# A change to a kernel

A Trainium2 kernel in raw Bass. Each change is traced through the code before it is run; then its result is given, and at the end why.

## The inputs

From the reference program:

~~~python
kernel_name = 'mk_macaron_d1_jaxref_r8_edc369'
_drawn_inputs = setup_inputs
def setup_inputs(seed: int=0):
    np.random.seed(seed)
    _w = jnp.asarray
    def _L0_attn_setup():
        import jax, jax.numpy as jnp
        import numpy as np
        D_MODEL = 128
        NUM_HEADS = 16
        B, S = (1, 512)
        key = jax.random.key(seed)
        kx, kq, kk, kv, ko = jax.random.split(key, 5)
        std = (1.0 / D_MODEL) ** 0.5
        def trunc(k):
            return std * jax.random.truncated_normal(k, -3.0, 3.0, (D_MODEL, D_MODEL), dtype=jnp.float32)
        return {'x': jax.random.normal(kx, (B, S, D_MODEL), dtype=jnp.float32), 'W_Q': trunc(kq), 'W_K': trunc(kk), 'W_V': trunc(kv), 'W_O': trunc(ko)}
    _L0_attn_in = _L0_attn_setup()
    def _L0_ffn_setup():
        import jax, jax.numpy as jnp
        import numpy as np
        NUM_EXPERTS = 8
        TOP_K = 2
        def _swiglu(x, w1, w2, w3):
            return jax.nn.silu(x @ w1) * (x @ w3) @ w2
        key = jax.random.key(seed)
        ks = jax.random.split(key, 9)
        B, S, D, H, E = (1, 128, 128, 128, NUM_EXPERTS)
        std = 0.02
        return {'x': jax.random.normal(ks[0], (B, S, D), jnp.float32), 'router_w': jax.random.normal(ks[1], (D, E), jnp.float32) * std, 'expert_bias': jnp.zeros((E,), jnp.float32), 'w1': jax.random.normal(ks[2], (E, D, H), jnp.float32) * std, 'w2': jax.random.normal(ks[3], (E, H, D), jnp.float32) * std, 'w3': jax.random.normal(ks[4], (E, D, H), jnp.float32) * std, 'sw1': jax.random.normal(ks[5], (D, H), jnp.float32) * std, 'sw2': jax.random.normal(ks[6], (H, D), jnp.float32) * std, 'sw3': jax.random.normal(ks[7], (D, H), jnp.float32) * std}
    _L0_ffn_in = _L0_ffn_setup()
    _d = {'L0_attn_x': _L0_attn_in['x'], 'L0_attn_W_Q': _L0_attn_in['W_Q'], 'L0_attn_W_K': _L0_attn_in['W_K'], 'L0_attn_W_V': _L0_attn_in['W_V'], 'L0_attn_W_O': _L0_attn_in['W_O'], 'L0_ffn_router_w': _L0_ffn_in['router_w'], 'L0_ffn_expert_bias': _L0_ffn_in['expert_bias'], 'L0_ffn_w1': _L0_ffn_in['w1'], 'L0_ffn_w2': _L0_ffn_in['w2'], 'L0_ffn_w3': _L0_ffn_in['w3'], 'L0_ffn_sw1': _L0_ffn_in['sw1'], 'L0_ffn_sw2': _L0_ffn_in['sw2'], 'L0_ffn_sw3': _L0_ffn_in['sw3']}
    _x0 = _d['L0_attn_x']
    _d['L0_attn_x'] = jax.random.normal(jax.random.fold_in(jax.random.key(seed), 1), (32, 256, 128), dtype=_x0.dtype)
    del _x0
    return _d
def setup_inputs(seed=0):
    import zlib
    import numpy as np
    out = dict(_drawn_inputs(seed))
    spreads = {'L0_ffn_expert_bias': (0.0, 0.8)}
    factors = {'L0_ffn_router_w': 8.0,
     'L0_ffn_w1': 8.0,
     'L0_ffn_w2': 8.0,
     'L0_ffn_w3': 8.0,
     'L0_ffn_sw1': 8.0,
     'L0_ffn_sw2': 8.0,
     'L0_ffn_sw3': 8.0}
    for name, (base, spread) in spreads.items():
        noise = np.random.default_rng([zlib.crc32(name.encode()), seed]).standard_normal(out[name].shape)
        drawn = base * np.exp(spread * noise) if base else spread * noise
        out[name] = jnp.asarray(drawn.astype(out[name].dtype))
    for name, factor in factors.items():
        out[name] = (out[name] * factor).astype(out[name].dtype)
    return out
~~~

## The kernel

This version passes the check below. Parts that the changes do not touch are left out, as marked.

~~~python
from contextlib import ExitStack
import concourse.bass as bass
from concourse import mybir
ALU = mybir.AluOpType
ACT = mybir.ActivationFunctionType
AX = mybir.AxisListType
F32 = mybir.dt.float32
F16 = mybir.dt.float16
BF16 = mybir.dt.bfloat16
P = 128
SEQ = 256
TILES = 4
CHUNK = TILES * P
CHUNKS = 32 * SEQ // CHUNK
# ... lines 15 to 18 left out
HEADS = 16
HEAD = P // HEADS
GROUPS = 4
ROWS = P // GROUPS
MAX_ROW = 3 * HEAD
OUT_ROWS = ROWS // 2
SCALE = float(HEAD) ** -0.5
UNITS = 4
# ... lines 27 to 37 left out
    return isinstance(c, int) and c == 0
def exists(c):
    return not isinstance(c, int) or 0 <= c < CHUNKS
def wait_count(eng, sem, value):
# ... lines 42 to 48 stand in the diff
def norm_stats(dve, nc, c, rows, buf, step, scaled, tiles=range(TILES)):
    if tiles[0] == 0:
        wait_count(dve, scaled, c)
    for t in tiles:
        nc.vector.bn_stats(buf["stats"][:, t, :], rows(t)).then_inc(step, 1)
# ... lines 54 to 58 left out
def norm_root(pool, nc, c, buf, step, rooted):
# ... lines 60 to 62 left out
    nc.gpsimd.tensor_tensor(buf["rstd"][:, :], buf["var_eps"][:, :], buf["power"][:, :], ALU.pow).then_inc(rooted, 1)
def norm_shift(pool, nc, n, c, buf, rooted, shifted):
    pool.wait_ge(rooted, 2 * c + 2)
    nc.gpsimd.tensor_tensor(buf["mean_root"][:, :], buf["moments"][:, :, 0], buf["rstd"][:, :],
                            ALU.mult).then_inc(shifted, 1)
    pool.wait_ge(shifted, 2 * n + 1)
    nc.gpsimd.tensor_scalar(buf["shift"][:, :], buf["mean_root"][:, :], -1.0, None, ALU.mult).then_inc(shifted, 1)
def norm_scale(dve, nc, c, rows, buf, rooted, scaled, tiles=range(TILES)):
    dve.wait_ge(rooted, 2 * c + 2)
    for t in tiles:
        last = nc.vector.tensor_scalar(buf["xn"][:, t, :], rows(t), buf["moments"][:, t, 0:1],
                                       buf["rstd"][:, t:t + 1], ALU.subtract, ALU.mult)
    if t == TILES - 1:
        last.then_inc(scaled, 1)
WEIGHTS = ("w1", "w3", "w2", "router", "attn")
class WeightPreparation:
    def __init__(self, nc, ctx, consts, w, ffn, attn, bias, router):
        def sb(name, shape, dt):
            return ctx.enter_context(nc.sbuf_tensor(name, shape, dt))
        def sem(name):
            return ctx.enter_context(nc.semaphore(name))
        self.nc, self.consts, self.w = nc, consts, w
# ... lines 85 to 89 left out
        self.loaded = {n: sem(f"{n}_loaded") for n in WEIGHTS}
        self.hi_done = {n: sem(f"{n}_hi_done") for n in WEIGHTS}
        self.lo_done = {n: sem(f"{n}_lo_done") for n in WEIGHTS}
        self.bias_loaded, self.zeroed, self.ident_done = sem("bias_loaded"), sem("zeroed"), sem("ident_done")
        self.pool_tables, self.dve_tables, self.attn_turned = sem("pool_tables"), sem("dve_tables"), sem("attn_turned")
    def view(self, name):
        return self.raw[name][:, :] if name == "router" else self.raw[name][:, :, :]
    def part(self, name, which):
        t = self.w[f"{name}_{which}"]
        return t[:, :] if name == "router" else t[:, :, :]
    def load(self, sp):
        for n in ("w1", "w3", "w2"):
# ... lines 102 to 104 left out
            if n == "w1":
                sp.dma_start(self.raw["router"][:, :], self.router).then_inc(self.loaded["router"], DMA)
                sp.dma_start(self.consts["bias"][:, :],
                             self.bias.rearrange("(a e) -> a e", a=1).to_broadcast([P, EXPERTS])
# ... lines 109 to 113 left out
    def pool_consts(self, pool):
        nc, consts = self.nc, self.consts
# ... lines 116 to 121 left out
        nc.gpsimd.memset(consts["eps"][:, :], LN_EPS).then_inc(self.pool_tables, 1)
        nc.gpsimd.memset(consts["power"][:, :], -0.5).then_inc(self.pool_tables, 1)
        for e in range(EXPERTS):
            nc.gpsimd.memset(consts["order"][:, e:e + 1], float(EXPERTS - e)).then_inc(self.pool_tables, 1)
    def wait_pool_tables(self, eng):
        eng.wait_ge(self.pool_tables, 3 + EXPERTS)
    def dve_consts(self, dve):
        nc, consts = self.nc, self.consts
        dve.wait_ge(self.ident_done, 1)
        ident = consts["ident"]
        nc.vector.tensor_copy(consts["ident16"][:, :], ident[:, :]).then_inc(self.dve_tables, 1)
        nc.vector.tensor_copy(consts["ident_b"][:, :], ident[:, :]).then_inc(self.dve_tables, 1)
    def wait_dve_tables(self, eng):
        eng.wait_ge(self.dve_tables, 2)
    def turn_attn(self, pe, bank):
        pe.wait_ge(self.loaded["attn"], self.loads("attn"))
        for i in range(len(self.attn)):
            last = self.nc.tensor.transpose(bank[:, i * P:(i + 1) * P], self.raw["attn"][:, i, :],
                                            self.consts["ident"][:, :])
        last.then_inc(self.attn_turned, 1)
    def high(self, act, name, bank=None):
        if name == "attn":
            act.wait_ge(self.attn_turned, 1)
            src = bank[:, :].rearrange("p (i n) -> p i n", n=P)
        else:
            act.wait_ge(self.loaded[name], self.loads(name))
            src = self.view(name)
        self.nc.scalar.activation(self.part(name, "hi"), src, ACT.Copy).then_inc(self.hi_done[name], 1)
    def low(self, eng, engine, name, bank=None):
        eng.wait_ge(self.hi_done[name], 1)
        src = bank[:, :].rearrange("p (i n) -> p i n", n=P) if name == "attn" else self.view(name)
        engine.tensor_tensor(self.part(name, "lo"), src, self.part(name, "hi"),
                             ALU.subtract).then_inc(self.lo_done[name], 1)
    def wait_split(self, eng, name):
        eng.wait_ge(self.lo_done[name], 1)
def ffn_phase(nc, x, consts, w, norms, phase, x_dram, out, gates_dram, prepare=None):
    with ExitStack() as ctx:
        def sb(name, shape, dt):
            return ctx.enter_context(nc.sbuf_tensor(f"{name}_{phase}", shape, dt))
        def bank(name):
            return ctx.enter_context(nc.psum_tensor(f"{name}_{phase}", [P, CHUNK], F32))
        def sem(name):
            return ctx.enter_context(nc.semaphore(f"{name}_{phase}"))
        ident = consts["ident"]
# ... lines 166 to 191 left out
        x_loaded = [sem(f"x_loaded{s}") for s in range(2)]
        gate_loaded = [sem(f"gate_loaded{e}") for e in range(EXPERTS)]
        xt_done, xhi_done, xlo_done = (sem(n) for n in ("xt_done", "xhi_done", "xlo_done"))
        logits_done, gate_step, silu_z_done, gate_tp_done, rows_done, rows_stored = (
            sem(n) for n in ("logits_done", "gate_step", "silu_z_done", "gate_tp_done", "rows_done", "rows_stored"))
        a_done, b_done, silu_done, prod_done, h_done = (
            sem(n) for n in ("a_done", "b_done", "silu_done", "prod_done", "h_done"))
        hhi_done, hlo_done, w2_done, x_added, stored = (
            sem(n) for n in ("hhi_done", "hlo_done", "w2_done", "x_added", "stored"))
        shifted = sem("shifted")
# ... lines 202 to 205 left out
        def _(sp):
            def load_x(c):
                src = x_dram.rearrange("(c p) d -> p c d", p=P)
                wait_count(sp, x_loaded[c % 2], c // 2 * DMA)
                sp.dma_start(x[:, c * TILES:(c + 1) * TILES, :],
                             src[:, c * TILES:(c + 1) * TILES, :]).then_inc(x_loaded[c % 2], DMA)
            def spread_gates(c):
# ... lines 213 to 216 left out
                for e in range(EXPERTS):
                    wait_count(sp, gate_loaded[e], c * DMA)
                    row = gates_dram[c % 2][e * TILES:(e + 1) * TILES, :].rearrange("(a t) n -> a (t n)", a=1)
                    sp.dma_start(gate_wide[c % 2][:, e, :], row.to_broadcast([P, CHUNK])).then_inc(gate_loaded[e], DMA)
            def store(c):
                dst = out.rearrange("(c p) d -> p c d", p=P)
# ... lines 223 to 241 left out
        def _(dve):
# ... lines 243 to 251 left out
            def split_x(c):
                dve.wait_ge(xhi_done, c + 1 - made)
                nc.vector.tensor_tensor(xt_lo[turned(c)][:, :], turn_bank[:, :], xt_hi[turned(c)][:, :],
                                        ALU.subtract).then_inc(xlo_done, 1)
            def gates(c, first, last):
# ... lines 257 to 261 left out
                for step in range(first, last):
# ... lines 263 to 270 left out
                    elif step == 1:
                        done = nc.vector.scalar_tensor_tensor(z, logits, -1.0, wide(top["peak"]), ALU.add, ALU.subtract)
                    elif step == 2:
                        done = nc.vector.tensor_tensor(below, z, g["silu_z"], ALU.subtract)
                    elif step == 3:
                        done = nc.vector.reciprocal(below, below)
                    elif step == 4:
                        done = nc.vector.tensor_tensor(g["expd"], g["silu_z"], below, ALU.mult)
# ... lines 279 to 282 left out
                    elif step == 7:
                        done = nc.vector.tensor_tensor(g["score"], g["expd"], wide(top["inverse"]), ALU.mult)
                    elif step == 8:
                        done = nc.vector.tensor_tensor(g["biased"], g["score"], bias, ALU.add)
                    elif step == 9:
                        done = nc.vector.tensor_reduce(top["best1"][:, :], g["biased"], AX.X, ALU.max)
                    elif step == 10:
                        done = nc.vector.tensor_tensor(g["hit"], g["biased"], wide(top["best1"]), ALU.is_equal)
                    elif step == 11:
                        done = nc.vector.tensor_tensor(g["rank"], g["hit"], order, ALU.mult)
                    elif step == 12:
                        done = nc.vector.tensor_reduce(top["who1"][:, :], g["rank"], AX.X, ALU.max)
                    elif step == 13:
                        done = nc.vector.tensor_tensor(first_hit, g["rank"], wide(top["who1"]), ALU.is_equal)
                    elif step == 14:
                        done = nc.vector.scalar_tensor_tensor(g["rest"], first_hit, -FAR, g["biased"],
# ... lines 299 to 301 left out
                    elif step == 16:
                        done = nc.vector.tensor_tensor(g["hit"], g["rest"], wide(top["best2"]), ALU.is_equal)
                    elif step == 17:
                        done = nc.vector.tensor_tensor(g["rank"], g["hit"], order, ALU.mult)
                    elif step == 18:
                        done = nc.vector.tensor_reduce(top["who2"][:, :], g["rank"], AX.X, ALU.max)
                    elif step == 19:
                        done = nc.vector.tensor_tensor(g["second"], g["rank"], wide(top["who2"]), ALU.is_equal)
                    elif step == 20:
                        done = nc.vector.tensor_tensor(chosen, g["second"], first_hit, ALU.add)
                    else:
                        wait_count(dve, gate_tp_done, c)
                        done = nc.vector.tensor_tensor(gate[:, :, :].rearrange("p e t -> p t e"), g["score"], chosen,
                                                       ALU.mult)
                    done.then_inc(gate_step, 1)
            def beside(c, e, place):
                at = GATE_PLACES_FIRST if c == 0 else GATE_PLACES
                if c + 1 < CHUNKS:
                    gates(c + 1, at[2 * e + place], at[2 * e + place + 1])
                if c + 2 < CHUNKS and (e, place) in GATES_BEGIN:
                    gates(c + 2, *GATES_BEGIN[e, place])
            def swiglu(c, e):
                n, k = c * STEPS + e, (c + e) % 2
                dve.wait_ge(silu_done, n + 1)
                if e == 0:
# ... lines 327 to 329 left out
                    nc.vector.tensor_tensor(h[e % 3][:, :], silu_shared[:, :], b_bank[k][:, :],
                                            ALU.mult).then_inc(h_done, 1)
# ... lines 332 to 335 left out
                nc.vector.tensor_tensor(prod[k][:, :], a_bank[k][:, :], gate_wide[c % 2][:, e - 1, :],
                                        ALU.mult).then_inc(prod_done, 1)
# ... lines 338 to 342 left out
                nc.vector.tensor_tensor(h[e % 3][:, :], prod[k][:, :], b_bank[k][:, :], ALU.mult).then_inc(h_done, 1)
            def residual(c):
                dve.wait_ge(w2_done, (c + 1) * STEPS)
                rows = x[:, c * TILES:(c + 1) * TILES, :]
                nc.vector.scalar_tensor_tensor(rows, y_bank[c % 2][:, :].rearrange("p (t d) -> p t d", d=P), 0.5, rows,
                                               ALU.mult, ALU.add).then_inc(x_added, 1)
            def chunk(c):
                for e in range(STEPS):
# ... lines 351 to 356 left out
                        residual(c - 1)
                    if e in (4, 5) and has_norm(c + 3):
                        stats(c + 3, range(2 * e - 8, 2 * e - 6))
# ... lines 360 to 365 stand in the diff
                norm(0)
            if prepare:
                prepare.low(dve, nc.vector, "router")
# ... lines 369 to 377 left out
            gates(0, 0, GATE_STEPS)
            split_x(1)
            if prepare:
# ... lines 381 to 388 stand in the diff
            def turn_x(c):
                pe.wait_ge(ln_done, norm0 + c + 1)
                wait_count(pe, xlo_done, c - made)
                if c > 1:
                    pe.wait_ge(rows_done, max(c - 1, 2))
                for t in range(TILES):
                    last = nc.tensor.transpose(turn_bank[:, t * P:(t + 1) * P], xn[:, t, :], ident[:, :])
                last.then_inc(xt_done, 1)
            def router(c):
# ... lines 398 to 400 left out
                for t in range(TILES):
                    tile = slice(t * P, (t + 1) * P)
                    hi, lo = xt_hi[turned(c)], xt_lo[turned(c)]
                    pairs = ((hi, w["router_hi"]), (hi, w["router_lo"]), (lo, w["router_hi"]))
                    for i, (xs, ws) in enumerate(pairs):
                        last = nc.tensor.matmul(logits[:, t, :], xs[:, tile], ws[:, :], start=(i == 0), stop=(i == 2))
                last.then_inc(logits_done, 1)
            def turn_gates(c):
# ... lines 409 to 411 left out
                nc.tensor.transpose(gate_tp, gate[:, :, :].rearrange("p e t -> p (e t)"),
                                    ident[:, :]).then_inc(gate_tp_done, 1)
# ... lines 414 to 419 left out
            def up(c, e):
# ... lines 421 to 424 left out
                for dst, name, done in ((a_bank, "w1", a_done), (b_bank, "w3", b_done)):
# ... lines 426 to 431 left out
                    pairs = ((w[name + "_hi"], xt_hi), (w[name + "_lo"], xt_hi), (w[name + "_hi"], xt_lo))
                    for i, (ws, xs) in enumerate(pairs):
                        last = nc.tensor.matmul(dst[k][:, :], ws[:, e, :], xs[s][:, :], start=(i == 0), stop=(i == 2))
                    last.then_inc(done, 1)
            def down(c, e):
# ... lines 437 to 445 left out
                for t in range(TILES):
                    tile = slice(t * P, (t + 1) * P)
                    for i, (hs, ws) in enumerate(pairs):
                        last = nc.tensor.matmul(y[:, tile], hs[k][:, tile], ws[:, e, :],
# ... lines 450 to 452 left out
                last.then_inc(w2_done, 1)
# ... lines 454 to 485 left out
        def _(act):
            def scale(c, tiles=range(TILES)):
                act.wait_ge(shifted, 2 * (c - 2 * made) + 2)
                wait_count(act, xt_done, c - made)
                for t in tiles:
                    last = nc.scalar.activation(xn[:, t, :], chunk_rows(x, c)(t), ACT.Identity,
                                                scale=buf["rstd"][:, t:t + 1], bias=buf["shift"][:, t:t + 1])
                if t == TILES - 1:
                    last.then_inc(ln_done, 1)
            def split_x(c):
                act.wait_ge(xt_done, c + 1 - made)
                wait_count(act, b_done, (c - 2) * STEPS)
                nc.scalar.activation(xt_hi[turned(c)][:, :], turn_bank[:, :], ACT.Copy).then_inc(xhi_done, 1)
# ... lines 499 to 501 left out
            def take_gates(c):
                act.wait_ge(gate_tp_done, c + 1)
                wait_count(act, rows_stored, c * DMA)
                nc.scalar.activation(gate_rows[:, :], gate_tp, ACT.Copy).then_inc(rows_done, 1)
            def silu_a(c, e):
# ... lines 507 to 510 left out
                dst = silu_shared if e == 0 else a_bank[k]
                nc.scalar.activation(dst[:, :], a_bank[k][:, :], ACT.Silu).then_inc(silu_done, 1)
            def split_h(c, e):
# ... lines 514 to 517 left out
                nc.scalar.activation(h_hi[k][:, :], h[k][:, :], ACT.Copy).then_inc(hhi_done, 1)
# ... lines 519 to 557 left out
        def _(pool):
# ... lines 559 to 561 left out
            def low_part(c, e):
# ... lines 563 to 565 left out
                nc.gpsimd.tensor_tensor(h_lo[k][:, :], h[k][:, :], h_hi[k][:, :], ALU.subtract).then_inc(hlo_done, 1)
# ... lines 567 to 576 left out
            if not made:
                root(0)
                root(1)
            if prepare:
# ... lines 581 to 600 stand in the diff
          ((), ("Q10",), ("Q11",)), (("x",), (), ("K10",)), (("q",), ("K11",), ("z0",)), (("m00", "m01"), (), ()))
JOBS = [name for unit in PLACES for place in unit for name in place]
SHIFT = {n: -2 if n in "xq" else -1 if n in ("m00", "m01") or n[0] in "qkQKv" else 1 if n == "z1" else 0 for n in JOBS}
BESIDE_FIRST = [JOBS.index(n) for n in ("z1", "Q10", "x", "q", "m00")]
# ... lines 605 to 608 left out
def job_at(c, name):
    if isinstance(c, int):
        turn = c + SHIFT[name]
        n = sum(len(jobs_of(t)) for t in range(-2, turn)) + jobs_of(turn).index(name)
# ... lines 613 to 618 stand in the diff
            return ctx.enter_context(nc.sbuf_tensor(f"{name}_at", shape, dt))
        def bank(name):
            return ctx.enter_context(nc.psum_tensor(f"{name}_at", [P, CHUNK], F32))
        def sem(name):
            return ctx.enter_context(nc.semaphore(f"{name}_at"))
        ident, ident16 = consts["ident"], consts["ident16"]
        buf, xn = norms, norms["xn"]
# ... lines 626 to 640 stand in the diff
        score_bank = [bank(f"score{s}") for s in range(2)]
        prob_bank = [bank(f"prob{i}") for i in range(3)]
        o_bank = bank("o")
        job_bank = [bank(f"job{s}") for s in range(2)]
        job_written = [sem(f"job_written{s}") for s in range(2)]
# ... lines 646 to 651 stand in the diff
            sem(n) for n in ("st_done", "exp_done", "masked", "pv_done", "o_step"))
        block = ctx.enter_context(nc.Block())
        def take(eng, c, name):
# ... lines 655 to 660 left out
        def unit_ahead(c, slot, b, j):
            at = b * UNITS + j + UNITS + 1
            later, at = divmod(at, 2 * UNITS)
            return (c + later, (slot + later) % 2, *divmod(at, UNITS)) if exists(c + later) else None
        def packed(pack, name):
            b, half = int(name[1]), int(name[2])
            return pack[:, 2 * half:2 * half + 2, b * SEQ:(b + 1) * SEQ]
        def v_places(slot):
            return v_ones[slot][:, :, :, :].rearrange("p t (n i) (k r) -> p (t n) (i k) r", i=2, r=OUT_ROWS)
        def last_weighed(do, c, b, j):
            if j == 0 and b == 1:
                do(c, 0)
            elif j == 0 and exists(c - 1):
                do(c - 1, 1)
        def unit_rows(j):
            return slice(ROWS * j, ROWS * (j + 1))
# ... lines 677 to 681 left out
        def _(pe):
# ... lines 683 to 686 left out
            def product(dst, pairs):
                for n, (stationary, moving) in enumerate(pairs):
                    last = nc.tensor.matmul(dst, stationary, moving, start=(n == 0), stop=(n == 2))
                return last
            w_hi, w_lo = w["attn_hi"], w["attn_lo"]
            def job(c, slot, name):
                kind = name[0]
                if kind == "x":
                    pe.wait_ge(ln_done, norm0 + c + 1)
                    dst, done = begin(c, name)
                    for t in range(TILES):
                        last = nc.tensor.transpose(dst[:, t * P:(t + 1) * P], xn[:, t, :], ident[:, :])
                elif kind in "qk":
                    if not is_first(c):
                        wait_taken(pe, c, "x")
                    dst, done = begin(c, name)
                    i = "qk".index(kind)
                    last = product(dst[:, :], ((w_hi[:, i, :], xt_hi[:, :]), (w_lo[:, i, :], xt_hi[:, :]),
                                               (w_hi[:, i, :], xt_lo[:, :])))
                elif kind in "QK":
                    m, b, half = kind.lower(), int(name[1]), int(name[2])
                    wait_taken(pe, c, m)
                    dst, done = begin(c, name)
# ... lines 710 to 717 stand in the diff
                        tile = slice(t * P, (t + 1) * P)
                        last = product(dst[:, tile], ((xt_hi[:, tile], w_hi[:, 2, :]), (xt_hi[:, tile], w_lo[:, 2, :]),
                                                      (xt_lo[:, tile], w_hi[:, 2, :])))
                elif kind == "z":
                    pe.wait_ge(ylo_done, 2 * c + int(name[1]) + 1)
                    dst, done = begin(c, name)
                    for t in range(2):
                        tile = slice(t * P, (t + 1) * P)
                        last = product(dst[:, tile], ((yt_hi[:, tile], w_hi[:, 3, :]), (yt_hi[:, tile], w_lo[:, 3, :]),
                                                      (yt_lo[:, tile], w_hi[:, 3, :])))
                elif kind == "m":
                    b, t = int(name[1]), int(name[2])
                    pe.wait_ge(max_done, c * 24 + (b + 1) * 12)
                    dst, done = begin(c, name)
                    for g in range(GROUPS):
                        last = nc.tensor.matmul(dst[:, g * P:(g + 1) * P],
                                                neg_max[b][:, t, g, :, :].rearrange("p j r -> p (j r)"), ident16[:, :],
                                                start=True, stop=True)
                last.then_inc(done, 1)
            def begin_scores(c, b, j, i):
# ... lines 738 to 742 left out
                dst = score_bank[(3 * j + i) % 2]
                groups = range(GROUPS) if i == 0 else range(2 * i - 2, 2 * i)
                keys = P if i == 0 else SEQ
                view = dst[:, :].rearrange("p (h k) -> p h k", k=keys)
                nc.tensor.matmul(view[:, :, keys - P:keys], consts["ident_b"][:, :],
                                 consts["causal"][:, :].unsqueeze(1).to_broadcast([P, len(groups), P]),
                                 start=True, stop=False, skip_group_check=True)
                return view, groups, keys
            def score_head(slot, b, j, i, part, h):
                view, groups, keys = part
                rows, first = unit_rows(j), b * SEQ
                q0 = first + (0 if i == 0 else P)
                last = nc.tensor.matmul(view[:, h, :], q_pack[slot][rows, groups[h], q0:q0 + P],
                                        k_pack[slot][rows, groups[h], first:first + keys], start=False,
                                        stop=(h == len(groups) - 1), skip_group_check=True)
                if h == len(groups) - 1:
                    last.then_inc(scored, 1)
            def scores(c, slot, b, j, parts=(0, 1, 2)):
                for i in parts:
                    part = begin_scores(c, b, j, i)
                    for h in range(len(part[1])):
                        score_head(slot, b, j, i, part, h)
            def begin_t(c, b, j, i):
                unit = c * 2 * UNITS + b * UNITS + j
                if j == 0 and i == 0:
# ... lines 768 to 774 stand in the diff
                queries = slice(keys.start, first + SEQ)
                width = queries.stop - queries.start
                groups = range(2 * i, 2 * i + 2) if i < 2 else range(GROUPS)
                last = nc.tensor.matmul(prob_bank[i][:, h * width:(h + 1) * width],
                                        k_pack[slot][rows, groups[h], keys], q_pack[slot][rows, groups[h], queries],
                                        start=True, stop=True)
                if h == len(groups) - 1:
                    last.then_inc(st_done, 1)
            def scores_t(c, slot, b, j, parts=(0, 1, 2)):
                for i in parts:
                    begin_t(c, b, j, i)
                    for h in range(2 if i < 2 else GROUPS):
# ... lines 787 to 799 left out
            def weigh(c, slot, b, j):
                unit = c * 2 * UNITS + b * UNITS + j
# ... lines 802 to 804 left out
                if j == 0:
                    wait_count(pe, o_step, (2 * c + b - 1) * O_STEPS + 1)
                for t in range(2):
                    for g in range(GROUPS):
                        src = (probs[j % 2][:, g // 2, (g % 2) * SEQ:(g % 2 + 1) * SEQ] if t == 0
                               else probs[j % 2][:, 2, g * P:(g + 1) * P])
                        pair = slice(j // 2 * SEQ + t * P, (j // 2 + 1) * SEQ)
                        last = nc.tensor.matmul(o_bank[g * ROWS:(g + 1) * ROWS, pair],
                                                v_ones[slot][:, 2 * b + t, GROUPS * g + j, :], src,
                                                start=(t == 0 and j % 2 == 0), stop=(t == 1 and j % 2 == 1),
                                                skip_group_check=True)
                last.then_inc(pv_done, 1)
            def turn(c, slot):
                for b in range(2):
                    for j in range(UNITS):
                        places = PLACES[b * UNITS + j]
# ... lines 821 to 828 left out
                        elif b == 1:
                            weigh(c, slot, 0, UNITS - 1)
                        elif exists(c - 1):
                            weigh(c - 1, 1 - slot, 1, UNITS - 1)
# ... lines 833 to 838 left out
            for j in range(UNITS):
                scores(0, 0, 0, j)
                turn_jobs(job, -1, 1, JOBS[BESIDE_FIRST[j]:BESIDE_FIRST[j + 1]])
            turn_jobs(job, -1, 1, JOBS[BESIDE_FIRST[UNITS]:])
            scores(0, 0, 1, 0)
            run_chunks(turn)
            weigh(CHUNKS - 1, 1, 1, UNITS - 1)
            turn_jobs(job, CHUNKS, 0, JOBS)
        @block.vector
        def _(dve):
# ... lines 849 to 853 left out
            def job(c, slot, name):
                kind = name[0]
                if kind in "QKv":
                    return
                src, done = take(dve, c, name)
                if kind == "x":
# ... lines 860 to 869 stand in the diff
                    last = nc.vector.tensor_tensor(q, src[:, :].rearrange("p (g q) -> p g q", q=P), q, ALU.add)
                elif kind == "z":
                    rows = x[:, bass.ds(c * TILES + 2 * int(name[1]), 2), :]
                    last = nc.vector.tensor_tensor(rows, rows, src[:, 0:SEQ].rearrange("p (t d) -> p t d", d=P),
                                                   ALU.add)
# ... lines 875 to 893 stand in the diff
            def maxima(c, b, j, parts=(0, 1, 2)):
                for i in parts:
                    n = c * 24 + b * 12 + 3 * j + i
                    dve.wait_ge(scored, n + 1)
                    src = score_bank[(3 * j + i) % 2][:, :].rearrange("p (h k) -> p h k", k=P if i == 0 else SEQ)
                    dst = (neg_max[b][:, 0, :, j, MAX_ROW] if i == 0 else neg_max[b][:, 1, 2 * i - 2:2 * i, j, MAX_ROW])
                    nc.vector.tensor_reduce(dst, src, AX.X, ALU.max, negate=True).then_inc(max_done, 1)
            def turn(c, slot):
                for b in range(2):
                    for j in range(UNITS):
                        places = PLACES[b * UNITS + j]
                        ahead = unit_ahead(c, slot, b, j)
                        if ahead:
                            maxima(ahead[0], *ahead[2:], parts=(0, 1))
                        turn_jobs(job, c, slot, places[0])
# ... lines 909 to 931 stand in the diff
            turn_jobs(job, -1, 1, JOBS[BESIDE_FIRST[UNITS]:])
            maxima(0, 1, 0)
            run_chunks(turn)
            for step in range(O_STEPS):
                divide(CHUNKS - 1, 1, step)
            turn_jobs(job, CHUNKS, 0, JOBS)
        @block.scalar
        def _(act):
            def job(c, slot, name):
                kind = name[0]
                if kind in "mz":
                    return
                src, done = take(act, c, name)
# ... lines 945 to 952 stand in the diff
                                         ACT.Copy).then_inc(done, 1)
                elif kind == "K":
# ... lines 955 to 960 stand in the diff
                                         ACT.Copy).then_inc(done, 1)
            def scale(c, tiles):
                act.wait_ge(shifted, 2 * (c - 2) + 2)
                wait_taken(act, c - 1, "x")
                for t in tiles:
                    last = nc.scalar.activation(xn[:, t, :], chunk_rows(x, c)(t), ACT.Identity,
                                                scale=buf["rstd"][:, t:t + 1], bias=buf["shift"][:, t:t + 1])
                if t == TILES - 1:
                    last.then_inc(ln_done, 1)
            def split_y(c, b):
                act.wait_ge(o_step, (2 * c + b + 1) * O_STEPS)
# ... lines 972 to 975 left out
                nc.scalar.activation(yt_hi[:, :], yt[:, :], ACT.Copy).then_inc(yhi_done, 1)
            def exponents(c, b, j):
                unit = c * 2 * UNITS + b * UNITS + j
# ... lines 979 to 984 left out
            def turn(c, slot):
                for b in range(2):
                    for j in range(UNITS):
                        exponents(c, b, j)
                        places = PLACES[b * UNITS + j]
                        turn_jobs(job, c, slot, places[0])
                        last_weighed(split_y, c, b, j - 1)
                        turn_jobs(job, c, slot, places[1])
                        turn_jobs(job, c, slot, places[2])
                        if b == 0 and j == 3:
# ... lines 995 to 1001 stand in the diff
            split_y(CHUNKS - 1, 1)
            turn_jobs(job, CHUNKS, 0, JOBS)
        @block.gpsimd
        def _(pool):
            def mask(c, b, j):
                unit = c * 2 * UNITS + b * UNITS + j
                for i in range(2):
                    pool.wait_ge(exp_done, unit * 3 + 2 + i)
                    pool.sem_inc(mask_begun, 1)
                    p = (probs[j % 2][:, 0:2, :].rearrange("p i (h q) -> p (i h) q", q=SEQ)[:, :, 0:P] if i == 0
# ... lines 1012 to 1017 stand in the diff
            def turn(c, slot):
# ... lines 1019 to 1029 stand in the diff
    with ExitStack() as ctx:
        def sb(name, shape, dt):
            return ctx.enter_context(nc.sbuf_tensor(name, shape, dt))
        x = sb("x", [P, CHUNKS * TILES, P], F32)
        consts = {
            "ident": sb("ident", [P, P], F32), "ident16": sb("ident16", [P, P], F16),
            "ident_b": sb("ident_b", [P, P], BF16), "causal": sb("causal", [P, P], BF16),
            "bias": sb("bias", [P, EXPERTS], F32), "order": sb("order", [P, EXPERTS], F32),
# ... lines 1038 to 1044 stand in the diff
        for part in ("hi", "lo"):
            w["router_" + part] = sb("router_" + part, [P, EXPERTS], F16)
            w["attn_" + part] = sb("attn_" + part, [P, 4, P], F16)
        ffn = {"w1": (L0_ffn_sw1, L0_ffn_w1), "w3": (L0_ffn_sw3, L0_ffn_w3), "w2": (L0_ffn_sw2, L0_ffn_w2)}
# ... lines 1049 to 1051 left out
        norms = {
            "stats": sb("stats", [P, TILES, 6], F32), "moments": sb("moments", [P, TILES, 2], F32),
            "rstd": sb("rstd", [P, TILES], F32), "var_eps": sb("var_eps", [P, TILES], F32),
            "power": consts["power"], "eps": consts["eps"], "spare": sb("spare", [P, 1], F32),
            "mean_root": sb("mean_root", [P, TILES], F32), "shift": sb("shift", [P, TILES], F32),
            "xn": sb("xn", [P, TILES, P], F32),
            "xt_hi": [sb(f"xt_hi{s}", [P, CHUNK], F16) for s in range(3)],
            "xt_lo": [sb(f"xt_lo{s}", [P, CHUNK], F16) for s in range(3)],
# ... lines 1060 to 1062 left out
        gates_dram = [nc.dram_tensor(f"gate_rows{s}", (EXPERTS * TILES, P), F32, kind="Internal").ap() for s in range(2)]
        with ExitStack() as first:
            prepare = WeightPreparation(nc, first, consts, w, ffn, attn, L0_ffn_expert_bias, L0_ffn_router_w)
            ffn_phase(nc, x, consts, w, norms, 0, x_dram, None, gates_dram, prepare)
        attention_phase(nc, x, consts, w, norms)
        ffn_phase(nc, x, consts, w, norms, 1, None, out_dram, gates_dram)
# ... lines 1069 to 1071 left out
def kernel(**inputs):
# ... lines 1073 to 1078 left out
    for name in _INS:
        a = _np.ascontiguousarray(inputs[name])
        arrays[f"in_{name}_dram"] = a
        args.append(nc.dram_tensor(f"in_{name}_dram", a.shape, _mybir.dt.from_np(a.dtype), kind="ExternalInput").ap())
    for i, (shape, dtype) in enumerate(_OUTS):
        dt = _mybir.dt.from_np(_np.dtype(dtype))
        args.append(nc.dram_tensor(f"out_{i}_dram", shape, dt, kind="ExternalOutput").ap())
# ... lines 1086 to 1089 left out
~~~

## The check

Each version is built for the chip and then run in the instruction-level simulator with its race detector on. The run must end, and the outputs must be finite and agree with the reference within bounds. A version can fail by a data race, a semaphore race, a deadlock, NaN or inf, wrong values, a read of memory that it has not written, or a refusal by the build. The simulator fills memory that was never written with NaN and refuses most reads of bytes that still belong to an earlier tile.

## Change 1, to the kernel above

~~~diff
--- before.py
+++ after.py
@@ -42,7 +42,7 @@
     if not isinstance(value, int) or value > 0:
         eng.wait_ge(sem, value)
 LN_STEPS = 2 * TILES
-O_STEPS = 4
+O_STEPS = 2
 def chunk_rows(x, c):
     first = (c - CHUNKS if isinstance(c, int) and c >= CHUNKS else c) * TILES
     return lambda t: x[:, first + t, :]
@@ -360,6 +360,10 @@
                     if e == 6 and has_norm(c + 3):
                         norm_moments(dve, nc, norm0 + c + 3, buf, ln_step)
                     beside(c, e, 1)
+                    if prepare and e in (7, 8) and SELECT_FROM <= c < SELECT_FROM + SELECT_PARTS // 2:
+                        select_heads(nc, consts, prepare.dve_tables, 2 * (c - SELECT_FROM) + e - 7)
+                    if prepare and e == 7 and c == SELECT_FROM + SELECT_PARTS // 2:
+                        select_max_row(nc, consts, prepare.dve_tables)
             if prepare:
                 prepare.dve_consts(dve)
             if not made:
@@ -381,8 +385,6 @@
                 prepare.low(dve, nc.vector, "attn", y_bank[1])
             for c in range(CHUNKS):
                 chunk(c)
-            if prepare:
-                select_heads(nc, consts, prepare.dve_tables)
             residual(CHUNKS - 1)
         @block.tensor
         def _(pe):
@@ -581,20 +583,21 @@
                 prepare.low(pool, nc.gpsimd, "w2")
             for c in range(CHUNKS):
                 chunk(c)
-def select_heads(nc, consts, done):
-    ident = consts["ident"][:, :].rearrange("p (g j d) -> p g j d", g=GROUPS, j=UNITS)
-    half = GROUPS // 2
-    for name, low_place in (("sel_q", 2), ("sel_k", 1)):
-        table = consts[name][:, :, :].rearrange("p g (j r) -> p g j r", r=ROWS)
-        for place in range(ROWS // HEAD):
-            for first in (0, half):
-                dst = table[:, first:first + half, :, place * HEAD:(place + 1) * HEAD]
-                if place == MAX_ROW // HEAD:
-                    nc.vector.tensor_scalar(dst, ident[:, first:first + half, :, :], 0.0, None,
-                                            ALU.mult).then_inc(done, 1)
-                else:
-                    src = half - first if place == low_place else first
-                    nc.vector.tensor_copy(dst, ident[:, src:src + half, :, :]).then_inc(done, 1)
+SELECT_PARTS = 10
+SELECT_FROM = 4
+def select_heads(nc, consts, done, part):
+    name = ("sel_q", "sel_k")[part // (SELECT_PARTS // 2)]
+    low_place = 2 if name == "sel_q" else 1
+    step = part % (SELECT_PARTS // 2)
+    if step < 2:
+        table = consts[name + ("_hi", "_lo")[step]]
+        nc.vector.memset(table[:, :, :], 0.0).then_inc(done, 1)
+        return
+    place = step - 2
+    table = consts[name + ("_lo" if place == low_place else "_hi")][:, :, :].rearrange("p g (j r) -> p (g j) r", r=ROWS)
+    ident = consts["ident"][:, :].rearrange("p (h d) -> p h d", d=HEAD)
+    nc.vector.tensor_copy(table[:, :, place * HEAD:(place + 1) * HEAD], ident).then_inc(done, 1)
+def select_max_row(nc, consts, done):
     nc.vector.tensor_reduce(consts["max_row"][:, :], consts["ident"][:, MAX_ROW:P:ROWS], AX.X,
                             ALU.add).then_inc(done, 1)
 PLACES = (((), ("Q00",), ("Q01",)), (("k",), (), ()), (("K00",), ("K01",), ("z1",)), (("m10", "m11"), ("v",), ()),
@@ -613,6 +616,7 @@
         return n % 2, n // 2
     n = sum(len(jobs_of(t)) for t in range(-2, 1)) + (SHIFT[name] - 1) * len(JOBS) + JOBS.index(name)
     return n % 2, c * (len(JOBS) // 2) + n // 2
+MAXIMA_SET, ALL_SET = 2, 4
 def attention_phase(nc, x, consts, w, norms):
     with ExitStack() as ctx:
         def sb(name, shape, dt):
@@ -626,15 +630,13 @@
         ln_step, ln_rooted, ln_done = norms["step"], norms["rooted"], norms["done"]
         norm0 = CHUNKS
         xt_hi, xt_lo = norms["xt_hi"][0], norms["xt_lo"][0]
-        stack = {m: [sb(f"{m}_stack{half}", [P, CHUNK], F16) for half in range(2)] for m in "qk"}
-        half_rows = (slice(0, P // 2), slice(P // 2, P))
+        split = {m: [sb(f"{m}_{part}", [P, CHUNK], F16) for part in ("hi", "lo")] for m in "qk"}
         q_pack = [sb(f"q_pack{s}", [P, GROUPS, CHUNK], F16) for s in range(2)]
         k_pack = [sb(f"k_pack{s}", [P, GROUPS, CHUNK], F16) for s in range(2)]
         v_ones = [sb(f"v_ones{s}", [P, TILES, HEADS, ROWS], F32) for s in range(2)]
         neg_max = [sb(f"neg_max{b}", [P, 2, GROUPS, UNITS, ROWS], F16) for b in range(2)]
         probs = [sb(f"probs{s}", [P, 3, CHUNK], F32) for s in range(2)]
         o_rows = sb("o_rows", [P, 2 * SEQ // ROWS, 2, OUT_ROWS], F32)
-        inv = sb("inv", [P, 2 * SEQ // ROWS, 2], F32)
         y = sb("y", [P, 2, SEQ // ROWS, OUT_ROWS], F32)
         yt = sb("yt", [P, SEQ], F32)
         yt_hi, yt_lo = sb("yt_hi", [P, SEQ], F16), sb("yt_lo", [P, SEQ], F16)
@@ -646,6 +648,7 @@
         job_taken = [sem(f"job_taken{s}") for s in range(2)]
         buffers_set = sem("buffers_set")
         xhi_done, qkhi_done, yhi_done, ylo_done = (sem(n) for n in ("xhi_done", "qkhi_done", "yhi_done", "ylo_done"))
+        divided = sem("divided")
         mask_begun, shifted = sem("mask_begun"), sem("shifted")
         scored, max_done = sem("scored"), sem("max_done")
         st_done, exp_done, masked, pv_done, o_step = (
@@ -710,8 +713,9 @@
                     tokens = slice(b * SEQ, (b + 1) * SEQ)
                     for i in range(2):
                         tile = dst[:, i * SEQ:(i + 1) * SEQ]
-                        last = nc.tensor.matmul(tile, consts["sel_" + m][:, 2 * half + i, :],
-                                                stack[m][half][:, tokens], start=True, stop=True)
+                        for n, part in enumerate(("hi", "lo")):
+                            last = nc.tensor.matmul(tile, consts[f"sel_{m}_{part}"][:, 2 * half + i, :],
+                                                    split[m][n][:, tokens], start=(n == 0), stop=(n == 1))
                 elif kind == "v":
                     dst, done = begin(c, name)
                     for t in range(TILES):
@@ -768,7 +772,7 @@
                     wait_taken(pe, c, f"m{b}0")
                     wait_taken(pe, c, f"m{b}1")
                 wait_count(pe, exp_done, unit * 3 - 2 + i)
-                pe.wait_ge(buffers_set, 1)
+                pe.wait_ge(buffers_set, ALL_SET)
             def head_t(slot, b, j, i, h):
                 rows, first = unit_rows(j), b * SEQ
                 keys = slice(first, first + P) if i < 2 else slice(first + P, first + SEQ)
@@ -860,10 +864,8 @@
                     dve.wait_ge(xhi_done, c)
                     last = nc.vector.tensor_tensor(xt_lo[:, :], src[:, :], xt_hi[:, :], ALU.subtract)
                 elif kind in "qk":
-                    for half, rows in enumerate(half_rows):
-                        dve.wait_ge(qkhi_done, c * 4 + (1 if kind == "q" else 3) + half)
-                        last = nc.vector.tensor_tensor(stack[kind][half][half_rows[1 - half], :], src[rows, :],
-                                                       stack[kind][half][rows, :], ALU.subtract)
+                    dve.wait_ge(qkhi_done, c * 2 + (1 if kind == "q" else 2))
+                    last = nc.vector.tensor_tensor(split[kind][1][:, :], src[:, :], split[kind][0][:, :], ALU.subtract)
                 elif kind == "m":
                     first = int(name[1]) * SEQ + int(name[2]) * P
                     q = q_pack[slot][:, :, first:first + P]
@@ -875,19 +877,12 @@
                 last.then_inc(done, 1)
             def divide(c, b, step):
                 n = 2 * c + b
-                if step > 0:
-                    dve.wait_ge(o_step, n * O_STEPS + step)
                 if step == 0:
                     dve.wait_ge(pv_done, (n + 1) * UNITS)
+                    wait_count(dve, divided, n)
                     done = nc.vector.transpose(o_rows[:, :, :, :].rearrange("p n i r -> p (n i r)"), o_bank[:, :])
-                elif step == 1:
-                    done = nc.vector.reciprocal(inv[:, :, :], o_rows[:, :, :, HEAD])
-                elif step == 2:
-                    done = nc.vector.tensor_tensor(y[:, :, :, :].rearrange("p s n (i d) -> p (s n) i d", d=HEAD),
-                                                   o_rows[:, :, :, 0:HEAD],
-                                                   inv[:, :, :].unsqueeze(3).to_broadcast(
-                                                       [P, 2 * SEQ // ROWS, 2, HEAD]), ALU.mult)
                 else:
+                    dve.wait_ge(divided, n + 1)
                     wait_count(dve, ylo_done, n)
                     done = nc.vector.transpose(yt[:, :], y[:, :, :, :].rearrange("p s n r -> p n s r"))
                 done.then_inc(o_step, 1)
@@ -909,23 +904,14 @@
                         last_weighed(lambda *seq: divide(*seq, 0), c, b, j)
                         if ahead:
                             maxima(ahead[0], *ahead[2:], parts=(2,))
-                        last_weighed(lambda *seq: divide(*seq, 1), c, b, j)
                         turn_jobs(job, c, slot, places[1])
-                        last_weighed(lambda *seq: divide(*seq, 2), c, b, j)
                         if b == 0 and j == 2:
                             norm(c + 2)
                         turn_jobs(job, c, slot, places[2])
-                        last_weighed(lambda *seq: divide(*seq, 3), c, b, j)
-            for s in range(2):
-                nc.vector.memset(neg_max[s][:, :, :, :, :].rearrange("p a b c d -> p (a b c d)"), 0.0)
-                v = v_places(s)
-                nc.vector.memset(v[:, :, 1:3, :].rearrange("p n i r -> p n (i r)"), 0.0)
-                nc.vector.memset(v[:, :, 0:4:3, HEAD + 1:OUT_ROWS], 0.0)
-                last = nc.vector.memset(v[:, :, 0:4:3, HEAD:HEAD + 1], 1.0)
-            last.then_inc(buffers_set, 1)
+                        last_weighed(lambda *seq: divide(*seq, 1), c, b, j)
             turn_jobs(job, -2, 0, JOBS)
             turn_jobs(job, -1, 1, JOBS[:BESIDE_FIRST[0]])
-            dve.wait_ge(buffers_set, 1)
+            dve.wait_ge(buffers_set, MAXIMA_SET)
             for j in range(UNITS):
                 maxima(0, 0, j)
                 turn_jobs(job, -1, 1, JOBS[BESIDE_FIRST[j]:BESIDE_FIRST[j + 1]])
@@ -945,8 +931,7 @@
                 if kind == "x":
                     nc.scalar.activation(xt_hi[:, :], src[:, :], ACT.Copy).then_inc(xhi_done, 1)
                 elif kind in "qk":
-                    for half, rows in enumerate(half_rows):
-                        nc.scalar.activation(stack[kind][half][rows, :], src[rows, :], ACT.Copy).then_inc(qkhi_done, 1)
+                    nc.scalar.activation(split[kind][0][:, :], src[:, :], ACT.Copy).then_inc(qkhi_done, 1)
                 elif kind == "Q":
                     wait_count(act, st_done, (c - 1) * 6 * UNITS)
                     nc.scalar.activation(packed(q_pack[slot], name), src[:, :].rearrange("p (g n) -> p g n", n=SEQ),
@@ -955,6 +940,7 @@
                     nc.scalar.activation(packed(k_pack[slot], name), src[:, :].rearrange("p (g n) -> p g n", n=SEQ),
                                          ACT.Identity, bias=consts["max_row"][:, :]).then_inc(done, 1)
                 elif kind == "v":
+                    act.wait_ge(buffers_set, ALL_SET)
                     wait_count(act, pv_done, (c - 1) * 2 * UNITS)
                     nc.scalar.activation(v_places(slot)[:, :, 0:4:3, 0:HEAD],
                                          src[:, :].rearrange("p (n i d) -> p n i d", i=2, d=HEAD),
@@ -995,7 +981,6 @@
                             scale(c + 2, range(2))
                         if b == 1 and j == 0:
                             scale(c + 2, range(2, TILES))
-            act.wait_ge(buffers_set, 1)
             turn_jobs(job, -2, 0, JOBS)
             turn_jobs(job, -1, 1, JOBS)
             run_chunks(turn)
@@ -1012,6 +997,14 @@
                          else probs[j % 2][:, 2, :].rearrange("p (h q) -> p h q", q=P))
                     nc.gpsimd.affine_select(out=p, in_=p, compare_op=ALU.is_ge, fill=0.0, base=0,
                                             pattern=[[0, GROUPS], [1, P]], channel_multiplier=-1).then_inc(masked, 1)
+            def quotient(c, b):
+                n = 2 * c + b
+                pool.wait_ge(o_step, n * O_STEPS + 1)
+                wait_count(pool, o_step, n * O_STEPS)
+                nc.gpsimd.tensor_tensor(y[:, :, :, :].rearrange("p s n (i d) -> p (s n) i d", d=HEAD),
+                                        o_rows[:, :, :, 0:HEAD],
+                                        o_rows[:, :, :, HEAD:HEAD + 1].to_broadcast([P, 2 * SEQ // ROWS, 2, HEAD]),
+                                        ALU.divide).then_inc(divided, 1)
             def low_y(c, b):
                 pool.wait_ge(yhi_done, 2 * c + b + 1)
                 nc.gpsimd.tensor_tensor(yt_lo[:, :], yt[:, :], yt_hi[:, :], ALU.subtract).then_inc(ylo_done, 1)
@@ -1019,11 +1012,21 @@
                 for b in range(2):
                     for j in range(UNITS):
                         mask(c, b, j)
+                        last_weighed(quotient, c, b, j)
                         last_weighed(low_y, c, b, j - 1)
                         if b == 0 and j == 2:
                             norm_root(pool, nc, norm0 + c + 2, buf, ln_step, ln_rooted)
                             norm_shift(pool, nc, c, norm0 + c + 2, buf, ln_rooted, shifted)
+            for s in range(2):
+                nc.gpsimd.memset(neg_max[s][:, :, :, :, :].rearrange("p a b c d -> p (a b c d)"),
+                                 0.0).then_inc(buffers_set, 1)
+            for s in range(2):
+                v = v_places(s)
+                nc.gpsimd.memset(v[:, :, 1:3, :].rearrange("p n i r -> p n (i r)"), 0.0)
+                nc.gpsimd.memset(v[:, :, 0:4:3, HEAD + 1:OUT_ROWS], 0.0)
+                nc.gpsimd.memset(v[:, :, 0:4:3, HEAD:HEAD + 1], 1.0).then_inc(buffers_set, 1)
             run_chunks(turn)
+            quotient(CHUNKS - 1, 1)
             low_y(CHUNKS - 1, 1)
 def macaron_kernel(nc, L0_attn_x, L0_attn_W_Q, L0_attn_W_K, L0_attn_W_V, L0_attn_W_O, L0_ffn_router_w,
                    L0_ffn_expert_bias, L0_ffn_w1, L0_ffn_w2, L0_ffn_w3, L0_ffn_sw1, L0_ffn_sw2, L0_ffn_sw3, out):
@@ -1038,7 +1041,7 @@
             "power": sb("power", [P, TILES], F32), "eps": sb("eps", [P, TILES], F32),
             "max_row": sb("max_row", [P, 1], F32),
         }
-        for n in ("sel_q", "sel_k"):
+        for n in ("sel_q_hi", "sel_q_lo", "sel_k_hi", "sel_k_lo"):
             consts[n] = sb(n, [P, GROUPS, P], F16)
         w = {f"{n}_{part}": sb(f"{n}_{part}", [P, STEPS, P], F16)
              for n in ("w1", "w3", "w2") for part in ("hi", "lo")}
~~~

### Trace

**Step 1. Hunks in order.**
- `O_STEPS` 4 → 2: scales `o_step` waits.
- FFN DVE `chunk`: spreads `select_heads` over parts and adds `select_max_row`; the call after the chunks goes.
- `select_heads`: four tables `sel_{q,k}_{hi,lo}`, fp16 [128, 4, 128], zeroed and then filled from `ident`.
- Constants `MAXIMA_SET, ALL_SET = 2, 4`.
- `stack` → `split` (same bytes); `inv` removed; semaphore `divided` added.
- PE Q/K jobs: two accumulated matmuls per tile.
- `begin_t` waits `buffers_set` 4.
- DVE q/k job: one subtraction, new `qkhi_done` counts.
- `divide`: two steps; reciprocal and multiply leave DVE.
- DVE turn and memsets: memsets leave; its wait becomes 2.
- Act: one copy for q/k; `v` waits `buffers_set` 4; the starting wait goes.
- Pool: `quotient`, memsets and a final `quotient`.
- Table allocation: 1 KiB each, two more than before.

**Step 2. Are all table parts issued?** CHUNKS = 8192/512 = 16. The guard is `4 <= c < 9`, e in (7, 8), part = 2(c-4)+e-7. c=4 gives 0, 1; c=6 gives 4, 5; c=8 gives 8, 9. `select_max_row` runs at c=9. `swiglu` indexes `gate_wide[..][:, e - 1, :]`, so the shared expert is e=0 and e=8 exists. The module names are defined before any call. All ten parts and the max row are issued.

**Step 3. Table contents.** Step 0/1 zero hi/lo; steps 2 to 4 fill places 0 to 2. For q, places 0 and 1 go to hi and 2 to lo. For k, 0 and 2 go to hi and 1 to lo. The score sum is qhi·khi + qhi·klo + qlo·khi, as the old `low_place` values 2 and 1 gave. The view `p g (j r) -> p (g j) r` has strides 128 and 32, so it merges to 16 blocks of 32; `ident` as `(h d)` is 16 blocks of 8. Shapes [128, 16, 8] agree and h = 4g+j. Columns 24 to 31 stay zero in both tables, which the max row at 24 needs.

**Step 4. Can a copy overtake its memset on DVE?** Part 0 (c4, e7) precedes part 2 (c5, e7); part 1 (c4, e8) precedes part 4 (c6, e7); part 5 (c6, e8) precedes part 7 (c7, e8); part 6 (c7, e7) precedes part 8 (c8, e7). Each gap is at least a chunk. Within it DVE runs `dve.wait_ge(silu_done, n + 1)` nine times. Silu output follows matmuls into `a_bank[k]`, a bank DVE read for an earlier n; the exact PE wait is left out. The printed `residual` wait `w2_done >= (c+1)*STEPS` also ties DVE to earlier `h_done` increments. The Trainium skill's VectorE page says ScalarE and VectorE queues are strict FIFO but warns that a same-engine read-after-write is unsafe without a semaphore; here the overlap is write-after-write, a chunk of cross-engine handshakes apart. `ident` is covered by `dve.wait_ge(self.ident_done, 1)`.

**Step 5. Does moving `dve_tables` increments early disturb a wait?** `wait_dve_tables` asks for 2, and the first two increments are always `ident16` and `ident_b`, on the same engine. Later ones only pass the threshold. Tables are read in the next phase's block, after the first block ends, as the old late writes were.

**Step 6. PE accumulation.** For tile i=0: hi starts, lo stops; then i=1 starts in the same bank. That start clears bits over the bank, but i=0 is already complete and data bytes survive. Unlike interleaved groups, nothing adds to i=0 afterward.

**Step 7. `split` counts and reuse.** Shifts order the jobs q0, k0, q1, k1. Act increments once each: q_c at 2c+1, k_c at 2c+2, matching `c * 2 + (1 if kind == "q" else 2)`. q0 waits 1, k7 waits 16, k15 waits 32. PE reads both halves after `wait_taken(pe, c, m)`, which follows DVE's own wait on Act. For reuse, Act takes Q11 of a chunk at unit 4 before writing the next q at unit 6, and K11 at unit 6 before the next k at unit 1 of the following turn. Act and DVE also never read that job bank together.

**Step 8. Memsets on Pool.** The two `neg_max` memsets bring 2; each v set adds 1 on its third memset, giving 4. The core-skew warning concerns reads of another core's partitions; each core does its memsets in order, and the last completes only when all cores have. `maxima` first writes after `buffers_set` 2, and PE's m job reads after `max_done`, which follows. `probs`·`v_ones` matmuls follow `begin_t`, which waits 4. Does removing Act's initial wait expose anything? Its only write to a memset buffer is `v_places(slot)`, now behind `act.wait_ge(buffers_set, ALL_SET)`. Pool issues the memsets before any wait, so that cannot stall.

**Step 9. Quotient handshake.** n=0: DVE step 0 waits `pv_done` 4, `o_step` → 1; Pool waits 1, `divided` → 1; DVE step 1 waits 1, `o_step` → 2; `split_y` waits 2. n=7: step 0 waits `divided` 7, so the previous `o_rows` reader is done; Pool waits 15, past 14, so the previous `y` reader is done; step 1 waits `divided` 8 and `ylo_done` 7, guarding `yt`; `split_y` waits 16. n=31: Pool waits 63, `divided` → 32, `o_step` → 64. PE reopens `o_bank` at (n-1)·2+1, exactly the transpose out of PSUM. The removed `o_step` self-waits are replaced by `divided`, with one incrementing engine each.

**Step 10. Can that handshake form a cycle?** At (b, j=0) Pool does `mask(c,b,0)` and then `quotient`; DVE does step 0, maxima part 2 and step 1 last. The mask needs `exponents(c,b,0)`, first in Act's unit, fed by this turn's transposed scores. Their m jobs were taken at unit 3 or 7, before. Part 2 of the maxima precedes DVE's blocking wait, so the score banks are free. The unit's jobs (Q00/Q01 or Q10/Q11) are taken by Act. `low_y` and `split_y` come a unit later. PE's interleaving in `turn` is left out; the printed edges hold no cycle. The tail has `quotient(15, 1)` before `low_y(15, 1)`, matching both DVE steps.

**Step 11. Operands.** Quotient: `y` as (s n) i d is [128, 16, 2, 8]; `o_rows[..., 0:8]` the same; divisor [128, 16, 2, 1] broadcast to it. All are SBUF fp32, so the rule that GpSimd cannot touch PSUM (Trainium skill, PSUM page) is respected. `ALU.divide` on this engine is not settled by the Trainium skill; `ALU.pow` already runs there. Column 8 is the positive sum through the ones column. SBUF growth is at most 2 KiB.

**Step 12. Weighing.** No fault was found. The riskiest access is Pool's read of `o_rows` and write of `y` between two DVE transposes, closed by `pool.wait_ge(o_step, n * O_STEPS + 1)` and `dve.wait_ge(divided, n + 1)`. Residual risk lies in the divide operation's legality and the unseen PE order. The forecast is a pass.

Verdict before the run: it passes the check (chance of passing: 82 in 100).

### Result

The version was refused by the build.

~~~text
AssertionError: tensor_tensor on nc.gpsimd: divide with in0 dt.float32, in1 dt.float32 and out dt.float32 has no Pool-engine datapath: with a floating-point out the Pool engine runs only pow, or add, subtract and mult on floating-point inputs (neuron-cc: NCC_IBIR766 "the Pool engine only supports pow/add/subtract/mult for float TensorTensor", or NCC_IXCG966 / NCC_IXCG083 when in0 is a 32- or 64-bit integer); use nc.vector.tensor_tensor
  line 36, in run_chunks: chunk(c, c % 2)
  line 1015, in turn: last_weighed(quotient, c, b, j)
  line 675, in last_weighed: do(c, 0)
  line 1004, in quotient: nc.gpsimd.tensor_tensor(y[:, :, :, :].rearrange("p s n (i d) -> p (s n) i d", d=HEAD),
~~~

## Trying a fix

The message refuses `nc.gpsimd.tensor_tensor` with divide when `in0`, `in1` and `out` are all float32: with a floating-point output, Pool runs only pow, add, subtract and mult. The call is in `quotient`, reached from `turn` through `last_weighed` at `do(c, 0)`. Its operands `y` and `o_rows` are both F32, so the added argument `ALU.divide` is the fault; step 11 left that operation open. The removed DVE pair was a reciprocal followed by `ALU.mult`. A repair can form both on Pool: pow with exponent -1.0, then mult, with a wait between them. That keeps the division off DVE, as the change intended, which the message's suggestion of `nc.vector` would not. `inv` returns, an exponent table is needed, and `divided` advances twice per sequence.

~~~diff
--- before.py
+++ after.py
@@ -617,5 +617,5 @@
     n = sum(len(jobs_of(t)) for t in range(-2, 1)) + (SHIFT[name] - 1) * len(JOBS) + JOBS.index(name)
     return n % 2, c * (len(JOBS) // 2) + n // 2
-MAXIMA_SET, ALL_SET = 2, 4
+MAXIMA_SET, ALL_SET = 3, 5
 def attention_phase(nc, x, consts, w, norms):
     with ExitStack() as ctx:
@@ -638,4 +638,6 @@
         probs = [sb(f"probs{s}", [P, 3, CHUNK], F32) for s in range(2)]
         o_rows = sb("o_rows", [P, 2 * SEQ // ROWS, 2, OUT_ROWS], F32)
+        inv = sb("inv", [P, 2 * SEQ // ROWS, 2], F32)
+        minus_one = sb("minus_one", [P, 2 * SEQ // ROWS, 2], F32)
         y = sb("y", [P, 2, SEQ // ROWS, OUT_ROWS], F32)
         yt = sb("yt", [P, SEQ], F32)
@@ -880,8 +882,8 @@
                 if step == 0:
                     dve.wait_ge(pv_done, (n + 1) * UNITS)
-                    wait_count(dve, divided, n)
+                    wait_count(dve, divided, 2 * n)
                     done = nc.vector.transpose(o_rows[:, :, :, :].rearrange("p n i r -> p (n i r)"), o_bank[:, :])
                 else:
-                    dve.wait_ge(divided, n + 1)
+                    dve.wait_ge(divided, 2 * n + 2)
                     wait_count(dve, ylo_done, n)
                     done = nc.vector.transpose(yt[:, :], y[:, :, :, :].rearrange("p s n r -> p n s r"))
@@ -1002,8 +1004,11 @@
                 pool.wait_ge(o_step, n * O_STEPS + 1)
                 wait_count(pool, o_step, n * O_STEPS)
+                nc.gpsimd.tensor_tensor(inv[:, :, :], o_rows[:, :, :, HEAD], minus_one[:, :, :],
+                                        ALU.pow).then_inc(divided, 1)
+                pool.wait_ge(divided, 2 * n + 1)
                 nc.gpsimd.tensor_tensor(y[:, :, :, :].rearrange("p s n (i d) -> p (s n) i d", d=HEAD),
                                         o_rows[:, :, :, 0:HEAD],
-                                        o_rows[:, :, :, HEAD:HEAD + 1].to_broadcast([P, 2 * SEQ // ROWS, 2, HEAD]),
-                                        ALU.divide).then_inc(divided, 1)
+                                        inv[:, :, :].unsqueeze(3).to_broadcast([P, 2 * SEQ // ROWS, 2, HEAD]),
+                                        ALU.mult).then_inc(divided, 1)
             def low_y(c, b):
                 pool.wait_ge(yhi_done, 2 * c + b + 1)
@@ -1018,4 +1023,5 @@
                             norm_root(pool, nc, norm0 + c + 2, buf, ln_step, ln_rooted)
                             norm_shift(pool, nc, c, norm0 + c + 2, buf, ln_rooted, shifted)
+            nc.gpsimd.memset(minus_one[:, :, :], -1.0).then_inc(buffers_set, 1)
             for s in range(2):
                 nc.gpsimd.memset(neg_max[s][:, :, :, :, :].rearrange("p a b c d -> p (a b c d)"),
@@ -1026,4 +1032,5 @@
                 nc.gpsimd.memset(v[:, :, 0:4:3, HEAD + 1:OUT_ROWS], 0.0)
                 nc.gpsimd.memset(v[:, :, 0:4:3, HEAD:HEAD + 1], 1.0).then_inc(buffers_set, 1)
+            pool.wait_ge(buffers_set, ALL_SET)
             run_chunks(turn)
             quotient(CHUNKS - 1, 1)
~~~

Pool now issues only pow and mult on float32, and `norm_root` already runs pow there. DVE waits on `divided` at 2n and 2n + 2, Pool at 2n + 1, with Pool the only incrementer. The exponent memset raises the `buffers_set` thresholds to 3 and 5. Two small tiles add 256 bytes per partition. The remaining risks are a hidden ordering fault among the memsets or the DVE and PE jobs; a pass is more likely than not. Chance of passing: 77 in 100.

The patched version passed the check.

The run confirms that pow followed by mult on Pool is accepted and that the outputs agree with the reference; it was not run on a chip. The patch cures the fault for the check and keeps the division off VectorE. It gives up the single instruction per quotient and 256 bytes per partition. Only `quotient` is limited to pow and mult: Pool still issues subtract in `low_y` and `low_part`, which the message allows. The thresholds rise because the exponent memset adds an increment ahead of the others. The run does not prove the added `pool.wait_ge(buffers_set, ALL_SET)` before `run_chunks(turn)` or the wait between pow and mult needed.

## Why change 1 failed

The rule comes from the builder: for `tensor_tensor` with a floating-point output, the Pool engine has no divide, and the assertion falls when the instruction is created. Before the change, VectorE formed the quotient in `divide` by `nc.vector.reciprocal` and a multiply, and Pool got no operation outside its list. The first quotient traced, at b = 1 and j = 0, is already refused.

On a chip. The build refuses this version, so no program exists and nothing reaches a chip.

The trace in hindsight. Step 11 went wrong. It wrote that "`ALU.divide` on this engine is not settled by the Trainium skill; `ALU.pow` already runs there" and left the new operation open, although it was the only divide placed on the Pool engine. Pow being accepted says nothing about divide. The printed code gave a warning rather than a proof: every Pool `tensor_tensor` shown before the change uses pow, mult or subtract, and the removed code divided on `nc.vector` with `reciprocal` and a multiply. Knowledge of the builder's operation list, which the message states, settles it. Step 12 named the legality of the divide as residual risk but ranked the `o_rows` handshake above it; the patched version keeps that handshake, with the `divided` counts doubled, and passes.

Step 4 also misplaces a source: the statement that the ScalarE and VectorE queues are strict FIFO stands on the TensorE and PSUM pages of the Trainium skill, not on its VectorE page. Nothing in the result turns on that.

To carry over. When a change moves arithmetic from VectorE to the Pool engine, check each ALU operation with its dtypes against what that engine accepts: by the message, a `tensor_tensor` with a float output allows only pow, or add, subtract and mult on float inputs.
